# A change to a kernel

A Trainium2 kernel in Tile. Each change is traced through the code before it is run; then its result is given, and at the end why.

## The inputs

The reference program's inputs, by name, type and shape:

~~~text
L0_attn_a_x: float32 [4, 256, 256]
L0_attn_a_W_in: float32 [9248, 256]
L0_attn_a_conv_w: float32 [512, 1, 4]
L0_attn_a_conv_b: float32 [512]
L0_attn_a_A_log: float32 [32]
L0_attn_a_D_param: float32 [512]
L0_attn_a_dt_bias: float32 [32]
L0_attn_a_W_out: float32 [256, 512]
L0_attn_b_Wq: float32 [2048, 256]
L0_attn_b_Wk: float32 [2048, 256]
L0_attn_b_Wv: float32 [4096, 256]
L0_attn_b_Wo: float32 [256, 4096]
L0_attn_b_Wq_conv: float32 [2048, 128, 4]
L0_attn_b_bq_conv: float32 [2048]
L0_attn_b_Wk_conv: float32 [2048, 128, 4]
L0_attn_b_bk_conv: float32 [2048]
L0_attn_b_Wg: float32 [16, 256]
L0_attn_b_bg: float32 [16]
L0_attn_b_Wb: float32 [16, 256]
L0_attn_b_bb: float32 [16]
L0_ffn_gate_w: float32 [16, 256]
L0_ffn_sgate_w: float32 [1, 256]
L0_ffn_w13: float32 [16, 352, 256]
L0_ffn_w2: float32 [16, 256, 176]
L0_ffn_shared_gate_up_w: float32 [1408, 256]
L0_ffn_shared_down_w: float32 [256, 704]
~~~

## The kernel

This version passes the check below. Parts that the changes do not touch are left out, as marked.

~~~python
from contextlib import ExitStack, contextmanager
import concourse.bass as bass
import concourse.tile as tile
from concourse import mybir
from concourse._compat import with_exitstack
from concourse.ap import dram_disjoint_views
from concourse.masks import make_identity
F32 = mybir.dt.float32
FR = mybir.dt.float32r
BF = mybir.dt.bfloat16
I32 = mybir.dt.int32
AF = mybir.ActivationFunctionType
ALU = mybir.AluOpType
AX = mybir.AxisListType
P = 128
NB, SEQ, DM = 4, 256, 256
T = NB * SEQ
NT = T // P
KC = DM // P
MH, MHD, DI = 32, 16, 512
AH, VE = 16, 256
NE, TOPK, EI, SI = 16, 4, 176, 704
EH = EI // 2
NSH = (SI + P - 1) // P
SREST = SI % P
NSLOT = T * TOPK // P + NE - 1
EARLY = 2
SURE = T * TOPK // P + 4
NS2 = NSLOT + NSLOT % 2
HS = SEQ // 2
MASKED = -1.0e30
NO_SYNC = mybir.DependencyInfo(mybir.DependencyClass.NoSync, mybir.DependencyReason.DATA)
PE, ACT, DVE, POOL = (
# ... lines 34 to 39 left out
def stack_kernel(
# ... lines 41 to 57 left out
    a_bbg,
    a_wo,
    f_w13,
    f_w2,
# ... lines 62 to 64 left out
):
    nc = tc.nc
    const = ctx.enter_context(tc.tile_pool(name="const", bufs=1))
    resid = ctx.enter_context(tc.tile_pool(name="resid", bufs=1))
    small = ctx.enter_context(tc.tile_pool(name="small", bufs=1))
    wpool = ctx.enter_context(tc.tile_pool(name="wpool", bufs=3))
    dram = ctx.enter_context(tc.tile_pool(name="dram", bufs=1, space=bass.MemoryType.DRAM))
    psw = ctx.enter_context(tc.tile_pool(name="psw", bufs=4, space=bass.MemoryType.PSUM))
    psacc = ctx.enter_context(tc.tile_pool(name="psacc", bufs=1, space=bass.MemoryType.PSUM))
    def first(fn):
        def run(*args):
            with tc.high_priority(400):
                return fn(*args)
        return run
    @contextmanager
    def behind(*before):
        with ExitStack() as held:
            for ins in before:
                held.enter_context(tc.issue_after(ins))
            yield
    @contextmanager
    def in_order(*engines):
        traced = nc.cur_bb.bb.instructions
        last = traced[-1]
        yield
        start = next(k for k in reversed(range(len(traced))) if traced[k] is last) + 1
        before = {}
        for ins in traced[start:]:
            if ins.engine in engines:
                if ins.engine in before:
                    tc.add_manual_dep(ins, before[ins.engine].name, NO_SYNC, reason="in_order")
                before[ins.engine] = ins
    def bank(name):
        return psw.tile([P, 512], F32, tag="bank", name=name)
    def acc_bank(j, name):
        return psacc.tile([P, 512], F32, tag=f"acc{j}", name=f"{name}_{j}")
    x = resid.tile([P, NT, DM], F32, tag="x", name="x")
# ... lines 102 to 104 left out
    ident = const.tile([P, P], F32, tag="ident", name="ident")
    make_identity(nc, ident)
    upto = const.tile([P, P], F32, tag="upto", name="upto")
# ... lines 108 to 111 left out
    after = const.tile([P, P], F32, tag="after", name="after")
# ... lines 113 to 116 left out
    lit = const.tile([P, 1], F32, tag="lit", name="lit")
    nc.gpsimd.memset(lit, 0.0)
    fpool = rpool = None
    before = const.tile([P, P], BF, tag="before", name="before")
# ... lines 121 to 124 left out
    ones = const.tile([P, P], BF, tag="ones", name="ones")
    nc.gpsimd.memset(ones, 1.0)
    def counted(name, n, step, base, lane_step):
        ci = small.tile([P, n], I32, tag="counted", name=f"{name}_i", bufs=1)
        nc.gpsimd.iota(ci, pattern=[[step, n]], base=base, channel_multiplier=lane_step)
        c = const.tile([P, n], F32, tag=name, name=name)
        nc.vector.tensor_copy(c, ci)
        return c
# ... lines 133 to 135 left out
    convw = const.tile([P, DI // P, 4], F32, tag="convw", name="convw")
    nc.gpsimd.dma_start(convw, m_convw)
    convb = const.tile([P, DI // P], F32, tag="convb", name="convb")
    nc.gpsimd.dma_start(convb, m_convb)
    dpar = const.tile([P, DI // P], F32, tag="dpar", name="dpar")
    nc.gpsimd.dma_start(dpar, m_d)
    dtb = const.tile([P, MH], F32, tag="dtb", name="dtb")
    nc.gpsimd.dma_start(dtb, m_dtb.partition_broadcast(P))
    alog = const.tile([P, MH], F32, tag="alog", name="alog")
    nc.gpsimd.dma_start(alog, m_alog.partition_broadcast(P))
    bbg = const.tile([P, 2 * AH], F32, tag="bbg", name="bbg")
    nc.gpsimd.dma_start(bbg, a_bbg.partition_broadcast(P))
    bconv = const.tile([P, 2, AH], F32, tag="bconv", name="bconv")
    nc.gpsimd.dma_start(bconv, a_bconv)
    def halves(hi, lo, src, hi_eng, lo_eng):
        a = (hi_eng.copy if hi_eng is nc.scalar else hi_eng.tensor_copy)(hi, src)
        return a.ins, lo_eng.tensor_sub(lo, src, hi).ins
    def pair(pool, shape, tag, name, bufs=None):
        kw = {} if bufs is None else {"bufs": bufs}
        return (
            pool.tile(shape, FR, tag=f"{tag}_h", name=f"{name}_h", **kw),
            pool.tile(shape, FR, tag=f"{tag}_l", name=f"{name}_l", **kw),
        )
    def load_split(shape, src, tag, name, hi_eng, lo_eng, bufs=3, sbufs=2, pool=wpool):
        st = pool.tile(shape, F32, tag=f"{tag}_s", name=f"{name}_s", bufs=sbufs)
        nc.sync.dma_start(st, src)
        w = pair(pool, shape, tag, name, bufs)
        halves(w[0], w[1], st, hi_eng, lo_eng)
        return w
    in_turn = False
    def pinned(ins):
        if in_turn:
            tc.keep_in_program_order(ins)
    def matmul(*args, **kw):
        pinned(nc.tensor.matmul(*args, **kw))
    def transpose(*args):
        pinned(nc.tensor.transpose(*args))
    def mm3(ps, a, b, start, stop, **kw):
        matmul(ps, a[0], b[0], start=start, stop=False, **kw)
        matmul(ps, a[0], b[1], start=False, stop=False, **kw)
        matmul(ps, a[1], b[0], start=False, stop=stop, **kw)
    def at(w, *idx):
        return (w[0][idx], w[1][idx])
    def small_w(src, n, name):
        return load_split([P, KC, n], src, f"sw{n}", name, nc.scalar, nc.vector, bufs=1, sbufs=1)
    class Normed:
        def __init__(self, tag, rows=None):
            self.tag, self.rows, self.T, self.tok = tag, rows, [None, None], [None] * NT
            self.mv = small.tile([P, NT, 2], F32, tag="ln_mv", name=f"mv_{tag}", bufs=2)
            self.rstd = small.tile([P, NT], F32, tag="ln_rstd", name=f"rstd_{tag}", bufs=2)
        @first
        def stats(self, half):
            tag, mv = self.tag, self.mv
            H = NT // 2
            s = slice(half * H, (half + 1) * H)
            for i in range(half * H, (half + 1) * H):
                st = small.tile([P, 6], F32, tag="ln_st", name=f"st_{tag}_{i}", bufs=3)
                nc.vector.bn_stats(st, x[:, i, :])
                nc.vector.bn_aggr(mv[:, i, :], st)
            with in_order(DVE):
                ve = small.tile([P, H], F32, tag="ln_ve", name=f"ve_{tag}_{half}", bufs=2)
                nc.vector.tensor_scalar_add(ve, mv[:, s, 1], 1e-5)
                sd = small.tile([P, H], F32, tag="ln_sd", name=f"sd_{tag}_{half}", bufs=2)
                nc.scalar.activation(sd, ve, AF.Sqrt)
                nc.vector.tensor_scalar_mul(ve, ve, -0.5)
                r0 = small.tile([P, H], F32, tag="ln_r0", name=f"r0_{tag}_{half}", bufs=2)
                nc.vector.reciprocal(r0, sd)
                t = small.tile([P, H], F32, tag="ln_t", name=f"t_{tag}_{half}", bufs=2)
# ... lines 204 to 206 left out
                for i in range(half * H, (half + 1) * H):
                    xn = small.tile([P, DM], F32, tag="xn", name=f"xn_{tag}_{i}", bufs=NT)
# ... lines 209 to 213 left out
                    self.tok[i] = xn
            self.last = ins.ins
        @first
        def turn(self, half):
            H = NT // 2
            xT = pair(resid, [P, KC, 512], f"xT{half}", f"xT_{self.tag}_{half}")
            for k in range(KC):
                pt = bank(f"pt_{self.tag}_{half}_{k}")
                for j in range(H):
                    transpose(pt[:, bass.ts(j, P)], self.tok[half * H + j][:, k * P : (k + 1) * P], ident)
                halves(xT[0][:, k], xT[1][:, k], pt, nc.scalar, nc.vector)
            self.T[half] = xT
    def tokens_first(v, zT, first_row, n):
        rows = slice(first_row, first_row + n)
        for i in range(v.shape[1]):
            transpose(v[:, i, :], zT[rows, bass.ts(i, P)], ident[rows, rows])
    def feature_proj(ps, xn, w, half):
        for k in range(KC):
            mm3(ps, w(k), at(xn.T[half], slice(None), k), k == 0, k == KC - 1)
    def narrow_proj(v, xn, w, n, half, name, pool, tag):
        ps = bank(name)
        feature_proj(ps, xn, lambda k: at(w, slice(None), k), half)
        zT = pool.tile([P, 512], F32, tag=tag, name=f"{name}_s")
        nc.scalar.copy(zT[:n], ps[:n, :])
        return lambda: tokens_first(v[:, half * (NT // 2) : (half + 1) * (NT // 2), :], zT, 0, n)
    def log1p_exp_neg_abs(z, n, tag):
        def t(what):
            s = small.tile([P, NT * 2 * AH], F32, tag=f"l1p_{what}", name=f"{what}_{tag}")
            return s[:, : NT * n].rearrange("p (t n) -> p t n", n=n)
# ... lines 243 to 256 left out
    def tile_sums(g, nh, tag):
        res = []
        for what, tri in (("cum", upto), ("rest", after)):
            ps = bank(f"ps_{what}_{tag}")[:, : NT * nh].rearrange("p (t h) -> p t h", h=nh)
            matmul(ps, tri, g, start=True, stop=True)
            s = small.tile([P, NT * MH], F32, tag=what, name=f"{what}_{tag}")
            s = s[:, : NT * nh].rearrange("p (h t) -> p t h", h=nh)
            nc.vector.tensor_copy(s, ps)
            res.append(s)
        return res
    @first
    def rows_to_dram(src, nh, dst, tag):
        per = P // NT
        flat = src.rearrange("p t h -> p (h t)")
        for g in range(nh // per):
            hs = bass.ts(g, per)
            ps = bank(f"ps_rt_{tag}_{g}")
            transpose(ps[:, :P], flat[:, bass.ts(g, P)], ident)
            s = small.tile([P, P], F32, tag="rt", name=f"rt_{tag}_{g}", bufs=2)
            nc.vector.tensor_copy(s, ps[:, :P])
            nc.sync.dma_start(dst[hs].rearrange("h t l -> (h t) l"), s)
# ... lines 278 to 281 left out
        def cols(c, t):
            return c.rearrange("p (b t) h -> p b t h", t=2)[:, :, t, h : h + 1].to_broadcast([P, NB, P])
# ... lines 284 to 296 left out
    def scores(sc, dec, kT, qT, tag, bs=range(NB)):
        for b in bs:
            ps = bank(f"sc_{tag}_{b}")
            first, second = bass.ds(b * SEQ, P), bass.ds(b * SEQ + P, P)
            matmul(ps[:, :SEQ], kT[:, first], qT[:, bass.ts(b, SEQ)], start=True, stop=True)
            matmul(ps[:, SEQ : SEQ + P], kT[:, second], qT[:, second], start=True, stop=True)
            nc.vector.tensor_mul(
                sc[:, b], ps[:, : SEQ + P].rearrange("p (k l) -> p k l", l=P), dec[:, b]
            )
    def add_transposed(acc, half, pool, tag):
        o = pool.tile([P, T], F32, tag="qk1", name=f"oT_{tag}_{half}", bufs=1).rearrange("p (k t) -> p k t", k=KC)
# ... lines 308 to 318 left out
    def mixer_a(xn, nxt):
        NC4 = DI // P
        with ExitStack() as lctx:
            big = lctx.enter_context(tc.tile_pool(name="a_big", bufs=1, reuse_waits="tile"))
            pro = tc.tile_pool(name="a_pro", bufs=2, reuse_waits="tile")
            work = pro.__enter__()
            valT = [big.tile([P, T], F32, tag=f"valT{c}", name=f"valT{c}") for c in range(NC4)]
            val = [big.tile([P, NT, 4, 48], F32, tag=f"val{c}", name=f"val{c}") for c in range(NC4)]
            gateT = [big.tile([P, T], F32, tag=f"gateT{c}", name=f"gateT{c}") for c in range(NC4)]
# ... lines 328 to 330 left out
            def val_gate(c, half):
                if half == 0:
                    wvg[c] = load_split([P, 2, KC, P], m_wvg[c], "w512", f"wvg_{c}", nc.scalar, nc.vector)
                    vps[c] = work.tile([P, NB, SEQ + 3], F32, tag="vp", name=f"vp_{c}")
                    nc.gpsimd.memset(vps[c][:, :, 0:3], 0.0)
                w, vp = wvg[c], vps[c]
                ps = bank(f"ps_val_{c}_{half}")
                feature_proj(ps, xn, lambda k: at(w, slice(None), 0, k), half)
                nc.scalar.copy(vp[:, 2 * half : 2 * half + 2, 3:], ps.rearrange("p (b l) -> p b l", l=SEQ))
                ps = bank(f"ps_gate_{c}_{half}")
                feature_proj(ps, xn, lambda k: at(w, slice(None), 1, k), half)
                nc.scalar.activation(gateT[c][:, bass.ts(half, 512)], ps, AF.Silu)
            def convolve(c):
                vp = vps[c]
                acc = valT[c].rearrange("p (b l) -> p b l", l=SEQ)
                nc.vector.tensor_scalar(
                    acc, vp[:, :, 0:SEQ], convw[:, c, 0:1], convb[:, c : c + 1], ALU.mult, ALU.add
                )
                for j in range(1, 4):
                    nc.vector.scalar_tensor_tensor(
                        acc, vp[:, :, j : j + SEQ], convw[:, c, j : j + 1], acc, ALU.mult, ALU.add
                    )
                nc.scalar.activation(acc, acc, AF.Silu)
            def turn_values(c):
                for half in range(2):
                    pt = bank(f"pt_val_{c}_{half}")
                    for j in range(4):
                        transpose(pt[:, bass.ts(j, P)], valT[c][:, bass.ts(4 * half + j, P)], ident)
                    pv = pt.rearrange("p (t g e d) -> p t g e d", t=4, e=2, d=MHD)
                    for e in range(2):
                        nc.vector.tensor_copy(
                            val[c][:, 4 * half : 4 * half + 4, :, 32 * e : 32 * e + MHD], pv[:, :, :, e, :]
                        )
# ... lines 364 to 366 left out
            def log_decays():
                z = small.tile([P, NT, MH], F32, tag="z_dt", name="z_dt")
                nc.vector.tensor_add(z, zdt, dtb.unsqueeze(1).to_broadcast([P, NT, MH]))
                l1p = log1p_exp_neg_abs(z, MH, "dt")
                nc.vector.scalar_tensor_tensor(z, z, 0.0, l1p, ALU.max, ALU.add)
                ea = small.tile([P, MH], F32, tag="ea", name="ea")
                nc.scalar.activation(ea, alog, AF.Exp)
                nc.vector.scalar_tensor_tensor(
                    z, z, -1.0, ea.unsqueeze(1).to_broadcast([P, NT, MH]), ALU.mult, ALU.mult
                )
                return z
            xn.stats(0)
            xn.turn(0)
            xn.stats(1)
            val_gate(0, 0)
            narrow_proj(zdt, xn, wdt, MH, 0, "ps_dt_0", work, "zT")()
            val_gate(1, 0)
            xn.turn(1)
            narrow_proj(zdt, xn, wdt, MH, 1, "ps_dt_1", work, "zT")()
            z = log_decays()
            val_gate(0, 1)
# ... lines 388 to 393 left out
            cum_d = dram.tile([MH, NT, P], F32, tag="cum_a", name="cum_a")
# ... lines 395 to 402 left out
            work = lctx.enter_context(tc.tile_pool(name="a_work", bufs=2, reuse_waits="tile"))
            def project(h):
                w = load_split([P, 2, KC, P], m_wbc[h], "w512", f"wbc_{h}", nc.scalar, nc.vector)
                dec = work.tile([P, NB, 3, P], F32, tag="dec", name=f"dec_{h}", bufs=5)
                decays(dec, cum_d, cum, rest, h)
                nc.scalar.activation(dec, dec, AF.Exp)
                bc = []
                for s in range(2):
                    t = work.tile([P, T], F32, tag=f"bc{s}", name=f"bc{s}_{h}")
# ... lines 412 to 417 left out
            def score(h, dec, bc):
                scores(dec, dec, bc[0], bc[1], f"a{h}")
                return h, dec
# ... lines 421 to 437 left out
            def drain(pend):
                nonlocal group, yps
                group.append(score(*pend))
                if len(group) == 4:
# ... lines 442 to 446 left out
                    if p == 1:
                        for half in range(2):
                            cols = bass.ts(half, 512)
                            y = gateT[c][:, cols]
                            tmp = work.tile([P, 512], F32, tag="ytmp", name=f"ytmp_{c}_{half}", bufs=1)
# ... lines 452 to 474 left out
            for n, h in enumerate(order):
# ... lines 476 to 483 left out
                if n == 20:
                    for c in range(NC4):
                        wout[c] = load_split([P, DM], m_wout[c], f"wout{c}", f"wout_{c}", nc.scalar, nc.vector, bufs=1, sbufs=1, pool=big)
                    project_out(0, [0, 1])
            drain(pend)
            project_out(0, [2, 3])
            nxt.stats(0)
            project_out(1, [0, 1, 2, 3])
            nxt.turn(0)
            nxt.stats(1)
    def route(tag, lg):
        nk = NT * TOPK
        H = NT // 2
        r = {}
        def t(name, shape, dtype=F32):
            return rpool.tile(shape, dtype, tag=name, name=f"{name}_{tag}")
# ... lines 500 to 527 left out
        def ranks():
            ps = acc_bank(1, f"ps_rank_{tag}")
            pre = ps[:, : NT * NE].rearrange("p (t e) -> p t e", e=NE)
            tot = ps[:, NT * NE : NT * NE + NE]
            matmul(pre, before, mb, start=True, stop=False, skip_group_check=True)
            for j in range(1, NT):
                matmul(
                    pre[:, j:, :], ones, mb[:, : NT - j, :], start=False, stop=j == NT - 1, skip_group_check=True
                )
            for i in range(NT):
                matmul(tot, ones, mb[:, i, :], start=False, stop=i == NT - 1, skip_group_check=True)
            r["pre"], r["tot"] = pre, tot
        @first
        def numbered():
            a, b = cnt
            nc.vector.tensor_single_scalar(a[:, :, NE:], rep[:, :, :NE], 0.0, ALU.is_lt)
            m = t("mask", [P, NT, NE])
            nc.vector.tensor_copy(m, a[:, :, NE:])
            for sh in (1, 2, 4, 8):
                nc.vector.tensor_add(b[:, :, NE:], a[:, :, NE:], a[:, :, NE - sh : 2 * NE - sh])
                a, b = b, a
            nc.vector.tensor_mul(m, m, a[:, :, NE:])
            r["cnt"] = m
# ... lines 551 to 588 left out
        def inverse(q):
            oh = rpool.tile([P, NT, P], FR, tag="oh", name=f"oh_{tag}_{q}", bufs=2)
            js = bass.ts(q, NT)
            def spread(what, n):
                return what[:, js].unsqueeze(2).to_broadcast([P, NT, n])
# ... lines 594 to 596 left out
            os = rpool.tile([P, NT, NS2], FR, tag="os", name=f"os_{tag}_{q}", bufs=2)
# ... lines 598 to 603 left out
        def inverse_sum(q):
            if q == 0:
                r["tab"] = acc_bank(2, f"ps_tab_{tag}")[:, :NS2]
            oh, os = r["inv", q]
            for j in range(NT):
                matmul(
                    r["tab"], oh[:, j], os[:, j], start=q + j == 0, stop=q == TOPK - 1 and j == NT - 1
                )
        @first
        def inverse_table():
            tab = r["tab"]
            ti = fpool.tile([P, NS2], I32, tag="ti", name=f"ti_{tag}")
            nc.vector.tensor_single_scalar(ti, tab, -1.0, ALU.add)
            gi = fpool.tile([P, NS2], I32, tag="gi", name=f"gi_{tag}")
            nc.vector.tensor_single_scalar(gi, ti, T - 1, ALU.bitwise_and)
            wi = fpool.tile([P, NS2], I32, tag="wi", name=f"wi_{tag}")
            nc.vector.tensor_single_scalar(wi, ti, 2 * TOPK * T - 1, ALU.bitwise_and)
            r["gather"], r["scatter"] = gi, wi
        def owners():
# ... lines 623 to 631 left out
            ei = fpool.tile([1, NSLOT], I32, tag="ei", name=f"ei_{tag}")
            nc.vector.tensor_single_scalar(ei, ef, float(NE - 1), ALU.min)
            used = fpool.tile([1, 1], I32, tag="used", name=f"used_{tag}")
            nc.vector.tensor_copy(used, r["end"][0:1, NE - 1 : NE])
            r["owner"], r["used"] = ei, used
        def picked():
            pick = t("pick", [P, TOPK, NT, NE])
            for k in range(TOPK):
                nc.vector.scalar_tensor_tensor(
                    pick[:, k], r["cnt"], float(k + 1), wts[:, :, :NE], ALU.is_equal, ALU.mult
                )
            ck = fpool.tile([P, TOPK, NT], F32, tag="ck", name=f"ck_{tag}")
            nc.vector.tensor_reduce(ck, pick, AX.X, ALU.add)
            r["ck"] = ck
        return r, weights, ranks, numbered, bases, inverse, inverse_sum, inverse_table, owners, picked
    def ffn(tag, xn, nxt):
        nonlocal fpool, rpool, in_turn
        with ExitStack() as fctx:
            fpool = fctx.enter_context(tc.tile_pool(name=f"f_{tag}", bufs=1, reuse_waits="tile"))
            w13 = fpool.tile([P, NE, KC, 2 * EI], F32, tag="w13", name=f"w13_{tag}")
            w2e = fpool.tile([EH, NE, 2, DM], F32, tag="w2e", name=f"w2e_{tag}")
            sdn = fpool.tile([P, NSH, DM], F32, tag="sdn", name=f"sdn_{tag}")
            hT = [fpool.tile([P, T], F32, tag=f"hT{c}", name=f"hT_{tag}_{c}") for c in range(NSH)]
            sg = fpool.tile([P, NT], F32, tag="sg", name=f"sg_{tag}")
            with ExitStack() as lctx:
                rpool = lctx.enter_context(tc.tile_pool(name=f"r_{tag}", bufs=1, reuse_waits="tile"))
                lg = acc_bank(0, f"ps_router_{tag}")[:, : NT * (NE + 1)].rearrange("p (t n) -> p t n", n=NE + 1)
                r, weights, ranks, numbered, bases, inverse, inverse_sum, inverse_table, owners, picked = route(tag, lg)
                wsh = [None] * NSH
                def fetch(c):
                    wsh[c] = load_split([P, 2, KC, P], f_sgu[c], "w512", f"sgu_{tag}_{c}", nc.scalar, nc.gpsimd)
                def up(c, half):
                    w = wsh[c]
                    pg, pu = bank(f"pg_{tag}_{c}_{half}"), bank(f"pu_{tag}_{c}_{half}")
                    feature_proj(pg, xn, lambda k: at(w, slice(None), 0, k), half)
                    feature_proj(pu, xn, lambda k: at(w, slice(None), 1, k), half)
                    if c == 0:
                        route_rows(half, pg)
                    nr = SREST if c == 0 else P
                    s = rpool.tile([P, 512], F32, tag="silu", name=f"silu_{tag}_{c}_{half}", bufs=2)
                    nc.scalar.activation(s[:nr], pg[:nr], AF.Silu)
                    nc.vector.tensor_mul(hT[c][:nr, bass.ts(half, 512)], s[:nr], pu[:nr])
                @first
                def route_rows(half, pg):
                    rows = slice(SREST, SREST + NE + 1)
                    lT = rpool.tile([P, 512], F32, tag="lT", name=f"lT_{tag}_{half}", bufs=1)
                    nc.scalar.copy(lT[rows], pg[rows])
                    tokens_first(lg[:, half * (NT // 2) : (half + 1) * (NT // 2), :], lT, SREST, NE + 1)
                def shared_down(i):
                    acc = acc_bank(i % 4, f"ps_sdn_{tag}_{i}")[:, :DM]
                    for c in range(NSH):
                        nr = SREST if c == 0 else P
                        matmul(acc, hT[c][:nr, bass.ts(i, P)], sdn[:nr, c], start=c == 0, stop=c == NSH - 1)
                    nc.vector.scalar_tensor_tensor(
                        x[:, i, :], acc, sg[:, i : i + 1], x[:, i, :], ALU.mult, ALU.add
                    )
                for c in range(3):
                    fetch(c)
                for e in range(NE):
                    nc.sync.dma_start(w13[:, e], f_w13[e])
# ... lines 692 to 696 left out
                up(2, 0)
                xn.turn(1)
                up(0, 1)
                weights(1)
                nc.scalar.activation(sg, lg[:, :, NE], AF.Sigmoid)
                fetch(3)
                up(1, 1)
                ranks()
                numbered()
                bases()
                fetch(4)
                up(2, 1)
                inverse(0)
                fetch(5)
                up(3, 0)
                inverse(1)
# ... lines 713 to 730 left out
            with ExitStack() as lctx:
                work = lctx.enter_context(tc.tile_pool(name=f"s_{tag}", bufs=3, reuse_waits="tile"))
                yk = nc.dram_tensor(f"yk_{tag}", [TOPK * T, DM], F32, kind="Internal").ap()
                yks = dram_disjoint_views(yk, NSLOT)
                def ring(n, shape, name, pool=work, dtype=F32):
                    return [pool.tile(shape, dtype, tag=f"{name}{i}", name=f"{name}{i}_{tag}", bufs=1) for i in range(n)]
                AHEAD = 6
# ... lines 738 to 747 left out
                def gather(s):
                    xg = xgs[s % AHEAD]
                    nc.gpsimd.indirect_dma_start(
                        out=xg,
                        out_offset=None,
                        in_=xn.rows[:, :],
                        in_offset=bass.IndirectOffsetOnAxis(ap=r["gather"][:, s : s + 1], axis=0),
                        bounds_check=T - 1,
                        oob_is_err=False,
                    )
                def turn(s):
                    ps, xg, xs = px[s % 2], xgs[s % AHEAD], xss[s % 3]
                    for k in range(KC):
                        transpose(ps[:, bass.ts(k, P)], xg[:, bass.ts(k, P)], ident)
                    halves(xs[0], xs[1], ps[:, :DM].rearrange("p (k t) -> p k t", t=P), nc.scalar, nc.vector)
                def expert(s):
                    e = nc.values_load(
                        r["owner"][0:1, s : s + 1],
                        engines=[mybir.EngineType.PE, mybir.EngineType.Activation, mybir.EngineType.DVE],
                        min_val=0,
                        max_val=NE - 1,
                        skip_runtime_bounds_check_because="counts at most 16 experts, and takes the least of that and 15",
                    )
                    st["e", s] = e
                    halves(wss[s % 2][0], wss[s % 2][1], w13[:, e], nc.scalar, nc.vector)
                def gate_up(s):
                    gu, xs, g, h = pgu[s % 2][:, : 2 * EI], xss[s % 3], gs[s % 2], hs[s % 2]
                    for k in range(KC):
                        mm3(gu, at(xs, slice(None), k), at(wss[s % 2], slice(None), k), k == 0, k == KC - 1)
                    nc.scalar.activation(g, gu[:, :EI], AF.Silu)
                    nc.vector.tensor_mul(h, g, gu[:, EI:])
                def turn_back(s):
                    ps, h, ht = ph[s % 2], hs[s % 2], hss[s % 3]
                    for j in range(2):
                        transpose(ps[:EH, bass.ts(j, P)], h[:, bass.ts(j, EH)], ident)
                    nc.vector.tensor_copy(ht, ps[:EH, :DM].rearrange("p (j t) -> p j t", t=P))
                def down_out(s):
                    y, ht, ys = py[s % 2][:, :DM], hss[s % 3], yss[s % 3]
                    for j in range(2):
                        matmul(y, ht[:, j], w2e[:, st["e", s], j, :], start=j == 0, stop=j == 1)
                    nc.scalar.copy(ys, y)
                    nc.gpsimd.indirect_dma_start(
                        out=yks[s][:, :],
                        out_offset=bass.IndirectOffsetOnAxis(ap=r["scatter"][:, s : s + 1], axis=0),
                        in_=ys,
                        in_offset=None,
                        bounds_check=TOPK * T - 1,
                        oob_is_err=False,
                    )
                for s in range(AHEAD):
                    gather(s)
                used = nc.values_load(
                    r["used"][0:1, 0:1],
                    min_val=1,
                    max_val=NSLOT,
                    skip_runtime_bounds_check_because="a sum over the experts of their tokens by 128, rounded up",
                )
                with ExitStack() as arms:
                    for s in range(-2, NSLOT + 2):
                        if s - 2 >= SURE and (s - 2 - SURE) % 2 == 0:
                            arms.enter_context(tc.If(used > s - 2))
                        if 0 <= s + 1 < NSLOT:
                            expert(s + 1)
                        if 0 <= s < NSLOT:
                            gate_up(s)
                        if 0 <= s - 1 < NSLOT:
                            turn_back(s - 1)
                        if 0 <= s - 2 < NSLOT:
                            down_out(s - 2)
                        if 0 <= s + 2 < NSLOT:
                            turn(s + 2)
                        if AHEAD <= s + 2 + AHEAD < NSLOT:
                            gather(s + 2 + AHEAD)
            with ExitStack() as lctx:
                work = lctx.enter_context(tc.tile_pool(name=f"c_{tag}", bufs=3, reuse_waits="tile"))
                nc.scalar.activation(lit, lit, AF.Sqrt)
                yv = yk.rearrange("(k t p) d -> p t k d", k=TOPK, p=P)
                def combine(i):
                    yt = yts[i]
                    if i >= EARLY:
                        shared_down(i)
                    y, ck = [yt[:, k] for k in range(TOPK)], [r["ck"][:, k, i : i + 1] for k in range(TOPK)]
                    for k in range(1, TOPK):
                        nc.scalar.activation(y[k], y[k], AF.Copy, scale=ck[k])
                    nc.vector.scalar_tensor_tensor(x[:, i, :], y[0], ck[0], x[:, i, :], ALU.mult, ALU.add)
                    nc.gpsimd.tensor_add(y[1], y[1], y[2])
                    nc.gpsimd.tensor_add(y[1], y[1], y[3])
                    nc.vector.tensor_add(x[:, i, :], x[:, i, :], y[1])
                    if nxt is None:
                        nc.sync.dma_start(out[i * P : (i + 1) * P, :], x[:, i, :])
                yts = []
                for i in range(NT):
                    yts.append(work.tile([P, TOPK, DM], F32, tag="yt", name=f"yt_{tag}_{i}", bufs=7))
                    nc.sync.dma_start(yts[i], yv[:, i])
                for i in range(NT // 2):
                    combine(i)
                if nxt is not None:
                    nxt.stats(0)
                with behind(*[nxt.last] if nxt is not None else []):
                    for i in range(NT // 2, NT):
                        combine(i)
                if nxt is not None:
                    nxt.turn(0)
                    nxt.stats(1)
    def mixer_b(xn, nxt):
        nonlocal in_turn
        with ExitStack() as lctx:
            big = lctx.enter_context(tc.tile_pool(name="b_big", bufs=1, reuse_waits="tile"))
            work = lctx.enter_context(tc.tile_pool(name="b_work", bufs=2, reuse_waits="tile"))
            xt = pair(big, [P, NT, DM], "xt", "xt_b")
            wbg = small_w(a_wbg, P, "wbg")
            zbg = bank("z_bg")[:, : NT * 2 * AH].rearrange("p (t n) -> p t n", n=2 * AH)
            even = pair(big, [P, NB, HS + 2], "even", "even")
            diff = pair(big, [P, 2, NB, HS + 2], "diff", "diff")
            raws = [big.tile([P, 2, SEQ + 2], F32, tag=f"raw{half}", name=f"raw{half}") for half in range(2)]
            for t in raws:
                nc.gpsimd.memset(t[:, :, 0:2], 0.0)
            for t in even:
                nc.gpsimd.memset(t[:, :, 0:1].bitcast(F32), 0.0)
            for t in diff:
                nc.gpsimd.memset(t[:, :, :, 0:1].bitcast(F32), 0.0)
            spare = [t.rearrange("p a b c -> p (a b c)") for t in pair(work, [P, KC, 2, 512], "o", "spare", 1)]
            n = NB * (HS + 2)
            even2 = [t[:, :n].rearrange("p (b i) -> p b i", b=NB) for t in spare]
            diff2 = [t[:, n : 3 * n].rearrange("p (e b i) -> p e b i", e=2, b=NB) for t in spare]
            for t in spare:
                nc.gpsimd.memset(
                    t[:, : 3 * n].rearrange("p (c i) -> p c i", i=HS + 2)[:, :, 0:1].bitcast(F32), 0.0
                )
            def terms(h, s):
                return (even2, diff2) if h < 2 and s else (even, diff)
            acc = [[acc_bank(2 * half + k, "acc_b") for k in range(KC)] for half in range(2)]
            ALLP = slice(None)
            cum = rest = rows_d = None
            @first
            def log_gates():
                zb = small.tile([P, NT, 2 * AH], F32, tag="z_dt", name="z_b")
                nc.vector.tensor_add(zb, zbg, bbg.unsqueeze(1).to_broadcast([P, NT, 2 * AH]))
                y = small.tile([P, NT * 2 * AH], F32, tag="l1p_y", name="y_beta")
                y = y.rearrange("p (t n) -> p t n", n=2 * AH)
                nc.vector.scalar_tensor_tensor(y, zb, -1.0, zb, ALU.mult, ALU.min)
                nc.scalar.activation(y, y, AF.Exp)
                nc.scalar.activation(y, y, AF.Ln, bias=1.0)
                nc.vector.scalar_tensor_tensor(zb, zb, 0.0, y, ALU.min, ALU.subtract)
                return zb
            @first
            def gate_rows(zb):
                cum, rest = tile_sums(zb[:, :, :AH], AH, "b")
                gated = small.tile([P, AH, NT], F32, tag="gated", name="gated").rearrange("p h t -> p t h")
                nc.vector.tensor_add(gated, cum, zb[:, :, AH:])
                rows_d = dram.tile([AH, NT, P], F32, tag="rows_b", name="rows_b")
                return cum, rest, gated, rows_d
            def fetch(h):
                return load_split([P, 2, KC, P], a_wqk[h], "w512", f"wqk_{h}", nc.scalar, nc.vector)
            def fetch_conv(h, s):
                st = work.tile([P, 6, P], F32, tag="wcv_s", name=f"wcv_{h}_{s}_s", bufs=2)
                nc.sync.dma_start(st[:, 0:4], a_wconv[h, s])
                nc.gpsimd.tensor_add(st[:, 4:6], st[:, 0:4:2], st[:, 1:4:2])
                w = pair(work, [P, 6, P], "wcv", f"wcv_{h}_{s}", 2)
                halves(w[0], w[1], st, nc.scalar, nc.vector)
                return w
            def decay(h):
                decs[h] = work.tile([P, 2, NB, 3, P], F32, tag="dec", name=f"dec_b{h}", bufs=2)
                for i in range(2):
                    dec[h + i] = decs[h][:, i]
                    decays(dec[h + i], rows_d, cum, rest, h + i)
            def exponential(h, each=False):
                d = decs.pop(h)
                for p in [d[:, 0], d[:, 1]] if each else [d]:
                    exp = nc.scalar.activation(p, p, AF.Exp)
                with behind(exp.ins):
                    nc.scalar.activation(lit, lit, AF.Silu)
            def proj(h, w, s, half):
                ps = bank(f"ps_qk_{h}_{s}_{half}")
                feature_proj(ps, xn, lambda k: at(w, ALLP, s, k), half)
                return nc.scalar.copy(raws[half][:, :, 2:], ps.rearrange("p (b l) -> p b l", b=2)).ins
            def neighbours(h, s, which=(0, 1)):
                body = slice(1, HS + 1)
                even, diff = terms(h, s)
                ds = {}
                for half in which:
                    raw, b2 = raws[half], slice(2 * half, 2 * half + 2)
                    halves(
                        even[0][:, b2, body], even[1][:, b2, body], raw[:, :, 2 : SEQ + 2 : 2], nc.vector, nc.vector
                    )
                    d = work.tile([P, 2, 2, HS], F32, tag="d", name=f"d_{h}_{s}_{half}", bufs=2)
                    nc.vector.tensor_sub(
                        d.rearrange("p e b i -> p b i e"),
                        raw[:, :, 1 : SEQ + 1].rearrange("p b (i e) -> p b i e", e=2),
                        raw[:, :, 2:].rearrange("p b (i e) -> p b i e", e=2),
                    )
                    ds[half] = d
                for half in which:
                    b2 = slice(2 * half, 2 * half + 2)
                    done["proj"] = halves(
                        diff[0][:, :, b2, body], diff[1][:, :, b2, body], ds[half], nc.scalar, nc.vector
                    )
            def conv(h, s, w):
                even, diff = terms(h, s)
                ps = [bank(f"ps_cv_{h}_{s}_{i}") for i in range(3)]
                for i, (r, js) in enumerate(
                    ((even, (4, 5)), (at(diff, ALLP, 0), (0, 2)), (at(diff, ALLP, 1), (1, 3)))
                ):
                    for j in range(2):
                        mm3(ps[i], at(w, ALLP, js[j]), at(r, ALLP, ALLP, slice(j, j + HS)), j == 0, j == 1)
                t = work.tile([P, T], F32, tag=f"qk{s}", name=f"qk_{h}_{s}", bufs=2 - s)
                tv = t.rearrange("p (i e) -> p i e", e=2)
                nc.scalar.copy(tv[:, :, 1], ps[0])
                nc.vector.tensor_add(tv[:, :, 0], ps[1], tv[:, :, 1])
                nc.vector.tensor_sub(tv[:, :, 1], tv[:, :, 1], ps[2])
                qk[h, s] = t
            def silu(h, s):
                for half in range(2):
                    c = qk[h, s][:, bass.ts(half, 512)]
                    nc.scalar.activation(c, c, AF.Silu, bias=bconv[:, s, h : h + 1])
            def value_out(h):
                wv = load_split([P, 2, DM], a_wv[h], "w512", f"wv_{h}", nc.scalar, nc.vector)
                wo = load_split([P, 2, DM], a_wo[h], "w512", f"wo_{h}", nc.scalar, nc.vector)
                ps = bank(f"ps_m_{h}")
                for f in range(KC):
                    for v in range(2):
                        mm3(ps[:, bass.ts(f, DM)], at(wv, ALLP, v, bass.ts(f, P)), at(wo, ALLP, v), v == 0, v == 1)
                m[h] = pair(work, [P, KC, DM], "m", f"m_{h}", 3)
                halves(m[h][0], m[h][1], ps.rearrange("p (f d) -> p f d", d=DM), nc.scalar, nc.vector)
            def mixed(g, half):
                o = pair(work, [P, KC, 2, 512], "o", f"o_{g}_{half}", 1)
                mix.append(o)
                for bb in range(2):
                    b = 2 * half + bb
                    for f in range(KC):
                        ps = bank(f"ps_o_{g}_{b}_{f}")
                        pv = ps.rearrange("p (h l) -> p h l", h=2)
                        cf = bass.ts(f, P)
                        mm3(
                            pv.rearrange("p h (t l) -> p h t l", l=P),
                            at(xt, ALLP, 2 * b, cf), at(S[half], ALLP, ALLP, bb, slice(0, 2)), True, False,
                            skip_group_check=True,
                        )
                        mm3(
                            pv[:, :, P:],
                            at(xt, ALLP, 2 * b + 1, cf), at(S[half], ALLP, ALLP, bb, 2), False, True,
                            skip_group_check=True,
                        )
                        c2 = bass.ts(bb, SEQ)
                        done["o"] = halves(o[0][:, f, :, c2], o[1][:, f, :, c2], pv, nc.scalar, nc.vector)
            def add_out(g, half):
                o, ms = mix.pop(), [m.pop(2 * g + i) if half else m[2 * g + i] for i in range(2)]
                for hh in range(2):
                    for k in range(KC):
                        for f in range(KC):
                            mm3(
                                acc[half][k],
                                at(ms[hh], ALLP, f, bass.ts(k, P)),
                                at(o, ALLP, f, hh),
                                g == 0 and hh == 0 and f == 0,
                                g == AH // 2 - 1 and hh == 1 and f == 1,
                            )
            S, m, dec, qk, mix, decs, done = [None, None], {}, {}, {}, [], {}, {}
            def score(h, bs=range(NB)):
                if h % 2 == 0:
                    for half in sorted({b // 2 for b in bs}):
                        S[half] = pair(work, [P, 2, 2, 3, P], f"S{half}", f"S_{h}_{half}", 1)
                d = dec[h]
                scores(d, d, qk[h, 1], qk[h, 0], f"b{h}", bs)
                for b in bs:
                    sb = at(S[b // 2], ALLP, h % 2, b % 2)
                    done["S"] = halves(sb[0], sb[1], d[:, b], nc.scalar, nc.gpsimd)
            in_turn = True
            w = fetch(0)
            zt = narrow_proj(zbg, xn, wbg, 2 * AH, 0, "ps_bg_0", work, "d")
            copied = proj(0, w, 0, 0)
            neighbours(0, 0, [0])
            value_out(0)
            zt()
            with behind(copied, xn.last):
                wcv = [fetch_conv(0, 0), None]
            proj(0, w, 1, 0)
            neighbours(0, 1, [0])
            with behind(copied, xn.last):
                value_out(1)
            xn.turn(1)
            zt = narrow_proj(zbg, xn, wbg, 2 * AH, 1, "ps_bg_1", work, "d")
            proj(0, w, 0, 1)
            zt()
            zb = log_gates()
            neighbours(0, 0, [1])
            proj(0, w, 1, 1)
            neighbours(0, 1, [1])
            conv(0, 0, wcv[0])
            with behind(*done["proj"]):
                w = fetch(1)
                wcv[1] = fetch_conv(0, 1)
                wcv[0] = fetch_conv(1, 0)
            cum, rest, gated, rows_d = gate_rows(zb)
            proj(1, w, 0, 0)
            rows_to_dram(gated, AH, rows_d, "b")
            proj(1, w, 0, 1)
            neighbours(1, 0)
            decay(0)
            conv(0, 1, wcv[1])
            silu(0, 0)
            silu(0, 1)
            exponential(0, True)
            with behind(*done["proj"]):
                for i in range(NT):
                    halves(xt[0][:, i], xt[1][:, i], xn.tok[i], nc.scalar, nc.gpsimd)
            for h in range(1, AH):
                g, odd = h // 2 - 1, h % 2
                if h > 1:
                    score(h - 1, range(NB // 2) if odd else range(NB))
                with behind(done["S"][0] if h > 1 else done["proj"][0]):
                    wcv[1] = fetch_conv(h, 1)
                conv(h, 0, wcv[0])
                proj(h, w, 1, 0)
                proj(h, w, 1, 1)
                neighbours(h, 1)
                if g >= 0:
                    mixed(g, odd)
                with behind(*done.get("o", done["proj"])):
                    silu(h, 0)
                if odd:
                    score(h - 1, range(NB // 2 if h > 1 else 0, NB))
                else:
                    value_out(h)
                if h + 1 < AH:
                    with behind(*done.get("o", ())):
                        w = fetch(h + 1)
                        wcv[0] = fetch_conv(h + 1, 0)
                conv(h, 1, wcv[1])
                silu(h, 1)
                if h + 1 < AH:
                    proj(h + 1, w, 0, 0)
                    proj(h + 1, w, 0, 1)
                    neighbours(h + 1, 0)
                    with behind(*done["proj"]):
                        if h == 1:
                            decay(2)
                        if odd:
                            exponential(h + 1)
                        elif h + 2 < AH:
                            decay(h + 2)
                if g >= 0:
                    add_out(g, odd)
                if odd and h > 1:
                    value_out(h)
            in_turn = False
            score(AH - 1)
            mixed(AH // 2 - 1, 0)
            add_out(AH // 2 - 1, 0)
            add_transposed(acc[0], 0, work, "b")
            nxt.stats(0)
            mixed(AH // 2 - 1, 1)
            add_out(AH // 2 - 1, 1)
            nxt.turn(0)
            add_transposed(acc[1], 1, work, "b")
            nxt.stats(1)
    def ffn_rows(tag):
        return dram.tile([T, DM], F32, tag=f"xn_{tag}", name=f"xn_d_{tag}")
    na, nf1, nb, nf2 = Normed("a"), Normed("f1", ffn_rows("f1")), Normed("b"), Normed("f2", ffn_rows("f2"))
    mixer_a(na, nf1)
    ffn("f1", nf1, nb)
    mixer_b(nb, nf2)
    ffn("f2", nf2, None)
def _laid_out(i):
    import numpy as np
    def k_major(w):
        return w.reshape(w.shape[0], KC, P).transpose(2, 1, 0)
    def padded(w, n):
        return np.concatenate([w, np.zeros((n - w.shape[0],) + w.shape[1:], w.dtype)])
    def chunks(*ws):
        return np.stack([w.reshape(-1, P, KC, P).transpose(0, 3, 2, 1) for w in ws], axis=2)
    a = {n[len("L0_attn_a_") :]: np.asarray(v) for n, v in i.items() if n.startswith("L0_attn_a_")}
    b = {n[len("L0_attn_b_") :]: np.asarray(v) for n, v in i.items() if n.startswith("L0_attn_b_")}
    f = {n[len("L0_ffn_") :]: np.asarray(v) for n, v in i.items() if n.startswith("L0_ffn_")}
    w_in = a["W_in"]
    conv = [b[n].reshape(AH, P, P, 4).transpose(0, 2, 3, 1) for n in ("Wq_conv", "Wk_conv")]
    sgu = f["shared_gate_up_w"]
    def shared(w, *more):
        return np.concatenate([padded(np.concatenate([w[SI - SREST :], *more]), P), w[: SI - SREST]])
    bc = w_in[2 * DI : 2 * DI + 2 * MH * P].reshape(2, MH * P, DM)
    arrays = {
        "x": a["x"].reshape(T, DM),
        "m_wbc": chunks(bc[0], bc[1]),
        "m_wvg": chunks(w_in[:DI], w_in[DI : 2 * DI]),
        "m_wdt": k_major(padded(w_in[2 * DI + 2 * MH * P :], P)),
        "m_convw": a["conv_w"].reshape(DI // P, P, 4).transpose(1, 0, 2),
        "m_convb": a["conv_b"].reshape(DI // P, P).T,
        "m_alog": a["A_log"],
        "m_d": a["D_param"].reshape(DI // P, P).T,
        "m_dtb": a["dt_bias"],
        "m_wout": a["W_out"].T.reshape(DI // P, P, DM),
        "a_wqk": chunks(b["Wq"], b["Wk"]),
        "a_wconv": np.stack(conv, axis=1),
        "a_bconv": np.stack([b[n].reshape(AH, P).T for n in ("bq_conv", "bk_conv")], axis=1),
        "a_wv": b["Wv"].reshape(AH, 2, P, DM).transpose(0, 2, 1, 3),
        "a_wbg": k_major(padded(np.concatenate([b["Wb"], b["Wg"]]), P)),
        "a_bbg": np.concatenate([b["bb"], b["bg"]]),
        "a_wo": b["Wo"].T.reshape(AH, 2, P, DM).transpose(0, 2, 1, 3),
        "f_w13": f["w13"].reshape(NE, 2 * EI, KC, P).transpose(0, 3, 2, 1),
        "f_w2": f["w2"].reshape(NE, DM, 2, EH).transpose(0, 3, 2, 1),
        "f_sgu": chunks(shared(sgu[:SI], f["gate_w"], f["sgate_w"]), shared(sgu[SI:])),
        "f_sdown": shared(f["shared_down_w"].T).reshape(NSH, P, DM).transpose(1, 0, 2),
    }
    return {n: np.ascontiguousarray(v) for n, v in arrays.items()}
def kernel(**inputs):
    import concourse.bacc as _bacc
    import concourse.tile as _tile
    from concourse import mybir as _mybir
    from concourse.bass_utils import run_bass_kernel_spmd as _run
    nc = _bacc.Bacc("TRN2", target_bir_lowering=False, num_devices=1)
    arrays, args = {}, []
    for name, v in _laid_out(inputs).items():
        arrays[f"in_{name}_dram"] = v
        args.append(nc.dram_tensor(f"in_{name}_dram", v.shape, _mybir.dt.from_np(v.dtype), kind="ExternalInput").ap())
    args.append(nc.dram_tensor("out_0_dram", (T, DM), F32, kind="ExternalOutput").ap())
    with _tile.TileContext(nc) as tc:
        stack_kernel(tc, *args)
    r = _run(nc, [arrays], core_ids=[0])
    return r.results[0]["out_0_dram"].reshape(NB, SEQ, DM)
~~~

## The check

Each version is built for the chip and then run in the instruction-level simulator with its race detector on. The run must end, and the outputs must be finite and agree with the reference within bounds. A version can fail by a data race, a semaphore race, a deadlock, NaN or inf, wrong values, a read of memory that it has not written, or a refusal by the build. The simulator fills memory that was never written with NaN and refuses most reads of bytes that still belong to an earlier tile. Tile gives a tile its slot at its first write; tiles of one tag take their slots in the order in which the code first writes them, while other ready work may be reordered; a deadlock over slots is found when the kernel is built. The race detector takes semaphore waits and drains, with what follows from them, as order. Queue order serves between TensorE's matmuls and transposes, except in the row-tile case below; on another engine it does not order a compute instruction's write after an earlier compute instruction's read, whatever the distance. It also counts as data races, when nothing orders them, two engines on one PSUM bank and 32-partition quadrant, reads included; two matmuls from different row tiles of one tiling mode into one bank and quadrant; and two Pool instructions in which different Q7 cores both read or both write the same 16 partitions, the cores being counted from each operand's start partition. A wait on an engine's compute instruction covers its earlier compute instructions. Most reads of SBUF or PSUM bytes last written under another tensor's name are refused, padding included.

## Change 1, to the kernel above

~~~diff
--- before.py
+++ after.py
@@ -960,9 +960,11 @@
                 for half in range(2):
                     c = qk[h, s][:, bass.ts(half, 512)]
                     nc.scalar.activation(c, c, AF.Silu, bias=bconv[:, s, h : h + 1])
-            def value_out(h):
+            def fetch_out(h):
                 wv = load_split([P, 2, DM], a_wv[h], "w512", f"wv_{h}", nc.scalar, nc.vector)
-                wo = load_split([P, 2, DM], a_wo[h], "w512", f"wo_{h}", nc.scalar, nc.vector)
+                return wv, load_split([P, 2, DM], a_wo[h], "w512", f"wo_{h}", nc.scalar, nc.vector)
+            def value_out(h, w=None):
+                wv, wo = w or fetch_out(h)
                 ps = bank(f"ps_m_{h}")
                 for f in range(KC):
                     for v in range(2):
@@ -1013,37 +1015,37 @@
                     sb = at(S[b // 2], ALLP, h % 2, b % 2)
                     done["S"] = halves(sb[0], sb[1], d[:, b], nc.scalar, nc.gpsimd)
             in_turn = True
-            w = fetch(0)
+            vo, w = fetch_out(0), fetch(0)
             zt = narrow_proj(zbg, xn, wbg, 2 * AH, 0, "ps_bg_0", work, "d")
             copied = proj(0, w, 0, 0)
             neighbours(0, 0, [0])
-            value_out(0)
+            value_out(0, vo)
             zt()
+            proj(0, w, 1, 0)
+            xn.turn(1)
+            zt = narrow_proj(zbg, xn, wbg, 2 * AH, 1, "ps_bg_1", work, "d")
             with behind(copied, xn.last):
                 wcv = [fetch_conv(0, 0), None]
-            proj(0, w, 1, 0)
-            neighbours(0, 1, [0])
-            with behind(copied, xn.last):
-                value_out(1)
-            xn.turn(1)
-            zt = narrow_proj(zbg, xn, wbg, 2 * AH, 1, "ps_bg_1", work, "d")
+                neighbours(0, 1, [0])
             proj(0, w, 0, 1)
             zt()
             zb = log_gates()
             neighbours(0, 0, [1])
+            with behind(copied, xn.last):
+                value_out(1)
             proj(0, w, 1, 1)
             neighbours(0, 1, [1])
+            w = fetch(1)
             conv(0, 0, wcv[0])
-            with behind(*done["proj"]):
-                w = fetch(1)
-                wcv[1] = fetch_conv(0, 1)
-                wcv[0] = fetch_conv(1, 0)
             cum, rest, gated, rows_d = gate_rows(zb)
             proj(1, w, 0, 0)
             rows_to_dram(gated, AH, rows_d, "b")
+            with behind(*done["proj"]):
+                wcv[1] = fetch_conv(0, 1)
+                wcv[0] = fetch_conv(1, 0)
+            decay(0)
             proj(1, w, 0, 1)
             neighbours(1, 0)
-            decay(0)
             conv(0, 1, wcv[1])
             silu(0, 0)
             silu(0, 1)
@@ -1067,6 +1069,9 @@
                     silu(h, 0)
                 if odd:
                     score(h - 1, range(NB // 2 if h > 1 else 0, NB))
+                    if h == 1:
+                        with behind(*done["S"]):
+                            decay(2)
                 else:
                     value_out(h)
                 if h + 1 < AH:
@@ -1080,8 +1085,6 @@
                     proj(h + 1, w, 0, 1)
                     neighbours(h + 1, 0)
                     with behind(*done["proj"]):
-                        if h == 1:
-                            decay(2)
                         if odd:
                             exponential(h + 1)
                         elif h + 2 < AH:
~~~

### Trace

1. The diff in order.
 - `value_out` is split. `fetch_out(h)` loads `wv` and `wo` (tag `w512`, 3 slots per half, 2 staging slots), and `value_out(h, w=None)` uses the pair given or fetches one.
 - `vo, w = fetch_out(0), fetch(0)` puts wv0 and wo0 ahead of wqk0 in `w512`.
 - `xn.turn(1)` and the second `narrow_proj` move before `fetch_conv(0, 0)` and `neighbours(0, 1, [0])`. Tags `d`, `bank`, `wcv`, `raws[0]`, `even2`, `diff2`.
 - `value_out(1)` moves behind `log_gates` and `neighbours(0, 0, [1])`.
 - `fetch(1)` moves before `conv(0, 0, ...)`, without `behind`. The two `fetch_conv` calls move after `rows_to_dram`, and `decay(0)` before `proj(1, w, 0, 1)`.
 - `decay(2)` moves within h = 1 to just after `score(0)`, under `behind(*done["S"])`. Tag `dec`, 2 slots.

2. Python values. `wv, wo = w or fetch_out(h)`: `vo` is a tuple of two pairs, so it is true, and unpacks into wv and wo. Each is an (hi, lo) pair, as `at(wv, ALLP, v, ...)` expects. The outer `w` stays fetch(0) because the parameter is local. Calls without a pair fetch wv before wo, as before. Shapes, dtypes and operands are those of the old calls.

3. Does `w512` deadlock with three slots? First writes in order: wv0, wo0, wqk0, wv1, wo1, wqk1. The first three fill the slots. wv1 and wo1 need two releases. wv0 and wo0 are last read in `value_out(0, vo)`, whose matmuls are pinned ahead of everything later on TensorE and depend only on their own loads and a bank. wqk0 stays live to `proj(0, w, 1, 1)`, which comes after `value_out(1)`. So at `value_out(1)` the slots are wqk0 + wv1 + wo1, exactly three. wqk1 needs one of them back; `value_out(1)` and `proj(0, w, 1, 1)` both precede `w = fetch(1)`, and neither reads it. The staging slots are freed by each load's own `halves`. In the loop, h = 1 then fetches wqk2, and h = 2 fetches wv2 and wo2, in the old order. No earlier reader depends on a later tile.

4. Is wqk0 overwritten in name too early? `w = fetch(1)` now stands before `conv(0, 0, wcv[0])`. The last `proj` of head 0 is the line `proj(0, w, 1, 1)` above it; `conv` takes wcv[0], not w. The next user is `proj(1, w, 0, 0)`, which wants head 1. Right.

5. Tag `wcv`, two slots. wcv_0_0 goes in one. `conv(0, 0, wcv[0])` is traced, then `wcv[1] = fetch_conv(0, 1)` takes the other and `wcv[0] = fetch_conv(1, 0)` waits for conv(0, 0). That conv's matmuls need only wcv_0_0, `even`, `diff` and three banks. `conv(0, 1, wcv[1])` follows, and at h = 1 `fetch_conv(1, 1)` waits for it. The rebinding of wcv[0] comes after its reader in the text, so conv(0, 0) has the right weights. The two-slot staging tag frees through its own `halves`.

6. `raws`. `proj(0, w, 0, 0)` writes raws[0], and `neighbours(0, 0, [0])` reads it. `proj(0, w, 1, 0)` rewrites it, and `neighbours(0, 1, [0])` now reads it after turn(1) and the narrow projection. Does anything write raws[0] between? `turn` writes xT, `narrow_proj` writes zT; the next writer of raws[0] is `proj(1, w, 0, 0)`, later still. raws[1] is written by `proj(0, w, 0, 1)`, read by `neighbours(0, 0, [1])`, rewritten by `proj(0, w, 1, 1)`, read by `neighbours(0, 1, [1])`; `value_out(1)` between touches neither. The values are the same.

7. `even`/`diff` and the spare set. `terms(0, 1)` gives even2, diff2. Half 0 is filled by the moved call and half 1 by `neighbours(0, 1, [1])`; both come before `conv(0, 1, wcv[1])`. Column 0 is zeroed by the memsets above. The set `even`, `diff` is read by conv(0, 0) before `neighbours(1, 0)` rewrites it, an overlap that Tile tracks on the same tiles.

8. Tag `d`, two slots, shared by zT and d. New order: zT0, d_0_0_0, zT1, d_0_1_0, d_0_0_1, d_0_1_1. zT1 needs a release: zT0 is read by `zt()`, which stands before it. Could that `zt` be held by zT1? Its transposes write `zbg`, first written there, and need only a bank. d_0_1_0 needs another release, such as that of d_0_0_0 after its diff halves. zT1 is read by the second `zt()`, before `neighbours(0, 0, [1])`, so d_0_0_1 has a slot. zT1 is written on partitions 0 to 31 (`zT[:n]`, n = 2·AH = 32) and `tokens_first` reads `rows` 0 to 31 only, so no bytes of another tile are read.

9. Banks, four slots. `zbg` is held from the first `zt()` to the read in `log_gates`. In between: proj(0,1,0) one bank, turn(1) two, narrow one, proj(0,0,1) one, each with its own evacuation. With three free slots each reuse waits for a copy traced earlier. The copy of proj(0,1,0) into raws[0] waits for the reads in `neighbours(0, 0, [0])`, which are earlier and free. `value_out(1)` now comes after `log_gates`, and conv(0, 0) asks for three banks when zbg is no longer needed. No circle. In the moved calls each group is closed before the next one starts in its bank; engines on a bank are ordered by Tile's tracking.

10. `behind` edges: do any point forward? `copied` is the ACT copy of proj(0, w, 0, 0); `xn.last` was set by nb's stats(1) in the previous layer. The enlarged block holds wcv_0_0 and neighbours(0, 1, [0]), both traced later. `behind(*done["proj"])` around the two conv loads now refers to the halves of neighbours(0, 1, [1]), earlier than both. `fetch(1)` without an edge loses only ordering advice; its data waits come from the tiles.

11. `decay(0)`: `cum`, `rest` and `rows_d` are bound by `gate_rows`, and `rows_to_dram(gated, AH, rows_d, "b")` is traced before it. The body of `decays` is left out, but its inputs exist under their names when it is called. `exponential(0, True)` pops decs[0] later.

12. `decay(2)` at h = 1: is `done["S"]` set? With h = 1 the first `if h > 1` is skipped, and `score(0, range(0, 4))` runs just before, filling `done["S"]` with an ACT and a Pool instruction. dec tiles are written in order 0, 2, 4. decs[2] takes the second slot, free of any dec_b0 release. `exponential(2)` in the same trip pops key 2, which exists, once only. At h = 2, `decay(4)` waits for dec_b0, whose readers in score(0) and score(1) precede it. The engines used in `decays` are not printed; an edge to an instruction of `score(0)`, which waits for nothing in `decay(2)`, closes no cycle here on any of them.

13. Tag `m`: m0, m1, m2 in three slots, m3 after add_out(0, 1) pops m0 and m1; unchanged. xT1 is written in `turn(1)` before the first half-1 projection. No tile or pool grows. Pool operands are those of the old code, all starting at partition 0.

14. Weighing: no fault was found. The tightest place is the `w512` ring holding wqk0, wv1 and wo1 at once; it is closed by `value_out(0, vo)` standing before `value_out(1)`, and `w = fetch(1)` after `proj(0, w, 1, 1)`. What remains is the omitted `decays` body. The forecast is a pass.

Verdict before the run: it passes the check (chance of passing: 88 in 100).

### Result

The version passed the check.

## Why change 1 passed

A near version deadlocked:

~~~text
DeadlockException: Deadlock detected!
Tile wcv_1_1_s_5907 (needed by I-5908, InstDMACopy from kernel.py::904) is waiting for a slot of tag 'wcv_s' of pool 'b_work' (bufs=2); all of that tag's slots are held by wcv_0_1_s_5802, wcv_1_0_s_5809.
Tile wv_2_s_6214 (needed by I-6215, InstDMACopy from kernel.py::161) is waiting for a slot of tag 'w512_s' of pool 'wpool' (bufs=2); all of that tag's slots are held by wo_1_s_5716, wqk_2_s_6020.
Tile wo_1_h_5718 (needed by I-5720, InstTensorCopy from kernel.py::151) is waiting for a slot of tag 'w512_h' of pool 'wpool' (bufs=3); all of that tag's slots are held by wqk_0_h_5573, wqk_1_h_5706, wv_1_h_5712.
[cut]
~~~

From that version to this one:

~~~diff
--- before.py
+++ after.py
@@ -961,7 +961,9 @@
                     c = qk[h, s][:, bass.ts(half, 512)]
                     nc.scalar.activation(c, c, AF.Silu, bias=bconv[:, s, h : h + 1])
-            def value_out(h):
+            def fetch_out(h):
                 wv = load_split([P, 2, DM], a_wv[h], "w512", f"wv_{h}", nc.scalar, nc.vector)
-                wo = load_split([P, 2, DM], a_wo[h], "w512", f"wo_{h}", nc.scalar, nc.vector)
+                return wv, load_split([P, 2, DM], a_wo[h], "w512", f"wo_{h}", nc.scalar, nc.vector)
+            def value_out(h, w=None):
+                wv, wo = w or fetch_out(h)
                 ps = bank(f"ps_m_{h}")
                 for f in range(KC):
@@ -1014,9 +1016,9 @@
                     done["S"] = halves(sb[0], sb[1], d[:, b], nc.scalar, nc.gpsimd)
             in_turn = True
-            w = fetch(0)
+            vo, w = fetch_out(0), fetch(0)
             zt = narrow_proj(zbg, xn, wbg, 2 * AH, 0, "ps_bg_0", work, "d")
             copied = proj(0, w, 0, 0)
             neighbours(0, 0, [0])
-            value_out(0)
+            value_out(0, vo)
             zt()
             proj(0, w, 1, 0)
@@ -1031,9 +1033,8 @@
             neighbours(0, 0, [1])
             with behind(copied, xn.last):
-                w1 = fetch(1)
                 value_out(1)
             proj(0, w, 1, 1)
             neighbours(0, 1, [1])
-            w = w1
+            w = fetch(1)
             conv(0, 0, wcv[0])
             cum, rest, gated, rows_d = gate_rows(zb)
~~~

The tightest place is the three-slot `w512` ring around `value_out(1)`. wqk_0 must stay live until `proj(0, w, 1, 1)`, which is traced after `value_out(1)`; with `in_turn` true, `tc.keep_in_program_order(ins)` keeps those TensorE matmuls in that order. wv_1 and wo_1 therefore take the other two slots, and nothing else fits. The line that keeps it right is `w = fetch(1)`, placed after `proj(0, w, 1, 1)` and `neighbours(0, 1, [1])`. By then `value_out(1)` and the last projection of head 0 release slots without needing wqk_1.

The near version had `w1 = fetch(1)` just before `value_out(1)`. Its message shows wo_1_h waiting while wqk_0_h, wqk_1_h and wv_1_h hold all three slots. wqk_0 is released only by `proj(0, w, 1, 1)`, wqk_1 only by head 1's projections, and wv_1 only by `value_out(1)`, which needs wo_1: a circle. The held staging tile wo_1_s fits this, since its split into wo_1_h cannot run. The `wcv_s` and wv_2_s waits are likely consequences further down. The rule comes from the code (three slots, pinned matmuls) and the message's list of holders.

The trace in hindsight. The forecast was right. Step 3 decided it: it counts wqk0, wv1 and wo1 as exactly three tiles and places wqk1 after both `value_out(1)` and `proj(0, w, 1, 1)`, the order whose reversal deadlocked. Steps 11 and 12 rest partly on the left-out body of `decays`; the result settles for the checker that moving `decay(0)` and `decay(2)` built and ran clean. Step 9's bank count (one, two, one, one between the first `zt()` and `log_gates`) recounts correctly, and the pass agrees with it. Behaviour on a chip is not run.

To carry over. When a weight prefetch moves across matmuls pinned in program order, list the live tiles of its tag at each consumer and check that enough slots for the tiles it needs have their last reader before the reader that still waits for a tile.
